# A change to a kernel

A Trainium2 kernel in raw Bass. Each change is traced through the code before it is run; then its result is given, and at the end why.

## The inputs

From the reference program:

~~~python
kernel_name = 'mk_flamingo_gated_d1_seqx_r4_3ae2ac'
~~~

The reference program's inputs, by name, type and shape:

~~~text
x: float32 [8, 512, 256]
ctx_1024: float32 [8, 512, 256]
g_xattn: float32 [1]
g_ffn: float32 [1]
L0_xattn_Wq: float32 [256, 256]
L0_xattn_bq: float32 [256]
L0_xattn_Wk: float32 [256, 256]
L0_xattn_bk: float32 [256]
L0_xattn_Wv: float32 [256, 256]
L0_xattn_bv: float32 [256]
L0_xattn_Wo: float32 [256, 256]
L0_xattn_bo: float32 [256]
L0_ffn_clip_x: float32 [1]
L0_ffn_clip_down: float32 [1]
L0_ffn_w_gate: float32 [704, 256]
L0_ffn_w_up: float32 [704, 256]
L0_ffn_w_down: float32 [256, 704]
~~~

## The kernel

This version passes the check below. Parts that the changes do not touch are left out, as marked.

~~~python
from contextlib import ExitStack
import concourse.bass as bass
from concourse import mybir
F32 = mybir.dt.float32
BF16 = mybir.dt.bfloat16
I16 = mybir.dt.int16
ALU = mybir.AluOpType
ACT = mybir.ActivationFunctionType
AX = mybir.AxisListType
RMAX = bass.bass_isa.ReduceOp.max
P = 128
B, S, D, H = 8, 512, 256, 16
DK = D // H
NC = S // P
DC = D // P
CT = B * P
BANK = 512
I = 704
IC = (I + P - 1) // P
IL = I - (IC - 1) * P
EPS = 1e-5
QMAX = 127.0
MAGIC = 12582912.0
LOWEST = -3.0e38
K_WRITTEN = (0, 1, 2)
Q_WRITTEN = (0, 3, 6)
# ... lines 27 to 31 left out
def row_copies(is_q, c):
    return [(is_q, c, *rows) for rows in (K_COPIED, Q_COPIED)[is_q]]
# ... lines 34 to 36 left out
def copy_rows(sp, k_stack, q_stack, what, k_copied, q_copied):
    is_q, c, dst, src = what
    stack, done = (q_stack, q_copied[c]) if is_q else (k_stack, k_copied[c])
    rows = stack[c].rearrange("h (r d) x -> h r (d x)", d=DK)
    sp.dma_start(rows[:, slice(*dst), :], rows[:, slice(*src), :]).then_inc(done, 16)
def bcast_rows(vec, n):
    return vec.rearrange("(a n) -> a n", a=1).to_broadcast([P, n])
# ... lines 44 to 48 left out
def spin(nc, count, out, weights, moving):
    for _ in range(count):
        nc.tensor.matmul(out, weights, moving, start=True, stop=True)
class Chain:
    def __init__(self, eng, sem):
        self.eng, self.sem, self.n = eng, sem, 0
    def __call__(self, ins):
        self.n += 1
        ins.then_inc(self.sem, 1)
        self.eng.wait_ge(self.sem, self.n)
KRING = 4
PARTS = 3
NT = NC * B
TB = 4
GB = 3
HALF = P // 2
# ... lines 65 to 68 left out
def load_pair(sp, p, k_stack, q_stack, even, odd, both, loaded):
    def rows(tile, stack, h, plan):
# ... lines 71 to 75 left out
    if even is not None:
        rows(even[0:HALF], k_stack, 2 * p, K_MAX_ROWS)
    if both is not None:
        for j in range(2):
            rows(both[j * HALF:(j + 1) * HALF], q_stack, 2 * p + j, Q_MAX_ROWS)
    if odd is not None:
        rows(odd[HALF:P], k_stack, 2 * p + 1, K_MAX_ROWS)
def prepare(nc, sem, x, ctx_in, wq, bq, wk, bk, wv, bv, wg, wu, wd, k_stack, q_stack, keep):
    wT, wd_T, w_scale, wd_row = keep["wT"], keep["wd_T"], keep["w_scale"], keep["wd_row"]
# ... lines 85 to 88 left out
    with ExitStack() as es:
        def sb(name, shape, dt=F32):
            return es.enter_context(nc.sbuf_tensor(name, shape, dt))
# ... lines 92 to 97 left out
        wq_s = sb("wq_s", [P, DC, D])
        wk_s = sb("wk_s", [P, DC, D])
        wv_s = sb("wv_s", [P, DC, D])
        bv_s = sb("bv_s", [P, D])
        rest = sb("rest", [P, UB, BANK])
        parts = sb("parts", [P, GB, 3, CT], BF16)
        wrow = sb("wrow", [P, 2 * IC, D])
        wrq = sb("wrq", [P, 2 * IC, D], BF16)
        wq_p = sb("wq_p", [P, DC, D])
        wk_p = sb("wk_p", [P, DC, D])
# ... lines 108 to 118 left out
        psT = es.enter_context(nc.psum_tensor("psT", [P, 2, BANK], F32))
        psP = es.enter_context(nc.psum_tensor("psP", [P, PSLOTS, BANK], F32))
        psV = es.enter_context(nc.psum_tensor("psV", [P, 2, BANK], F32))
        s = {n: sem(n) for n in (
# ... lines 123 to 126 left out
        x_loaded = [sem(f"x_loaded{i}") for i in range(2)]
        c_loaded = [sem(f"c_loaded{i}") for i in range(2)]
# ... lines 129 to 161 left out
        with nc.Block() as block:
            @block.sync
            def _(sp):
# ... lines 165 to 177 left out
                sp.dma_start(bv_s[:], bcast_rows(bv, D)).then_inc(s["v_w_loaded"], 16)
                load_ctx(1)
                load_x(1)
                for i, w in enumerate((wg, wu)):
                    sp.dma_start(wrow[:, i * IC:i * IC + IC - 1, :],
                                 w[0:(IC - 1) * P, :].rearrange("(c p) n -> p c n", p=P)).then_inc(s["ffn_w_loaded"], 16)
                    for half in range(2):
                        sp.dma_start(wrow[half * IL:(half + 1) * IL, i * IC + IC - 1, :], w[(IC - 1) * P:I, :]
                                     ).then_inc(s["ffn_w_loaded"], 16)
                sp.dma_start(drow, wd.rearrange("(c p) n -> p c n", p=P)).then_inc(s["ffn_w_loaded"], 16)
                for c in range(NC):
# ... lines 189 to 192 left out
                    for g in range(GROUPS):
# ... lines 194 to 203 left out
                        stack, written = ((k_stack, K_WRITTEN), (q_stack, Q_WRITTEN))[m]
                        h0 = dc * (H // DC)
                        for part, r in enumerate(written):
                            sp.dma_start(stack[c, h0:h0 + H // DC, r * DK:(r + 1) * DK, :].rearrange("h d x -> d h x"),
                                         parts[:, u % GB, part, :]).then_inc(stacked[u % GB], 16)
# ... lines 209 to 211 left out
            def _(pool):
# ... lines 213 to 217 left out
                for u in range(NC * UN):
                    g, n = u // 2, u % 2
                    col = slice(n * BANK, (n + 1) * BANK)
# ... lines 221 to 225 left out
                pool.memset(keep["k_first"][HALF:P], 0.0).then_inc(s["k_zeroed"], 1)
# ... lines 227 to 230 left out
            def _(pe):
# ... lines 232 to 252 left out
                def project(c, i):
# ... lines 254 to 263 left out
                    for kc in range(DC):
                        last = nc.tensor.matmul(psP[:, u % PSLOTS, :], w_p[:, kc, dc * P:(dc + 1) * P],
                                                aT[:, kc, n * BANK:(n + 1) * BANK],
                                                start=kc == 0, stop=kc == DC - 1)
                    last.then_inc(s["projected"], 1)
                def project_v(v):
# ... lines 270 to 274 left out
                    for j in range(2):
                        b = 2 * b2 + j
                        for kc in range(DC):
                            last = nc.tensor.matmul(psV[:, v % 2, j * D:(j + 1) * D],
# ... lines 279 to 281 left out
                def turn_weights(t):
# ... lines 283 to 289 left out
                    for dc in range(DC):
# ... lines 291 to 296 left out
                        else:
                            for half in range(2):
                                last = nc.tensor.transpose(turned[half * IL:(half + 1) * IL], drq[:, dc, i:i + IL],
# ... lines 300 to 326 left out
            def _(act):
# ... lines 328 to 330 left out
                def copy_ctx(k):
# ... lines 332 to 336 left out
                    nc.scalar.activation(cT[:, c % 2, w // 2, (w % 2) * BANK:(w % 2 + 1) * BANK],
                                         psT[:, k % 2, :], ACT.Copy).then_inc(s["c_copied"], 1)
                def store_weights(t):
                    act.wait_ge(s["w_turned"], t + 1)
                    if t < 2 * IC:
                        nc.scalar.activation(
                            wT[:, t // IC, :, (t % IC) * P:(t % IC + 1) * P],
                            psT[:, t % 2, :].bitcast(BF16)[:, 0:2 * P].rearrange("p (c n) -> p c n", n=P),
                            ACT.Copy).then_inc(s["w_stored"], 1)
                    else:
                        nc.scalar.activation(wd_T[:, t - 2 * IC, :], psT[:, t % 2, :].bitcast(BF16)[:, 0:D],
                                             ACT.Copy).then_inc(s["w_stored"], 1)
                def second_part(u):
                    g, n = u // 2, u % 2
                    act.wait_ge(s["rest_ready"], u + 1)
                    nc.scalar.activation(parts[:, g % GB, 1, n * BANK:(n + 1) * BANK], rest[:, u % UB, :],
                                         ACT.Copy).then_inc(s["part2_ready"], 1)
                act.wait_ge(s["ones_set"], 1)
                nc.scalar.activation(warm[:], ones[:, 0:B], ACT.Sqrt).then_inc(s["warmed"], 1)
                def permute(w_p, w_s, loaded):
                    act.wait_ge(s[loaded], 16)
                    nc.scalar.activation(w_p[:].rearrange("p c (e d h) -> p (c e) d h", e=DC, d=DK),
                                         w_s[:].rearrange("p c (e h d) -> p (c e) d h", e=DC, d=DK),
                                         ACT.Copy).then_inc(s["w_permuted"], 1)
# ... lines 361 to 365 left out
                for c in range(NC):
                    for i in range(UN):
# ... lines 368 to 374 left out
                        nc.scalar.activation(parts[:, g % GB, 0, n * BANK:(n + 1) * BANK], psP[:, u % PSLOTS, :],
# ... lines 376 to 392 left out
                nc.scalar.activation(wd_row[:], psT[:, 0, 0:D], ACT.Copy).then_inc(s["w_stored"], 1)
            @block.vector
            def _(dve):
                step = Chain(dve, s["chain"])
                def variance(c):
# ... lines 398 to 401 left out
                    step(last)
                    for b in range(B):
                        last = nc.vector.bn_aggr(mv[:, b, :], stats[:, b, :])
                    step(last)
                    nc.vector.tensor_scalar(ve[:], mv[:, :, 1], EPS, None, ALU.add).then_inc(s["var_ready"], 1)
                def normalise(c):
                    xc = xb[:, c % 2]
                    dve.wait_ge(s["root_ready"], c + 1)
                    step(nc.vector.reciprocal(rstd[:], root[:]))
                    step(nc.vector.tensor_tensor(tmp[:], rstd[:], rstd[:], ALU.mult))
                    step(nc.vector.tensor_tensor(tmp[:], tmp[:], ve[:], ALU.mult))
                    step(nc.vector.tensor_scalar(tmp[:], tmp[:], -0.5, 1.5, ALU.mult, ALU.add))
                    step(nc.vector.tensor_tensor(rstd[:], rstd[:], tmp[:], ALU.mult))
                    for b in range(B):
                        last = nc.vector.tensor_scalar(xc[:, b, :], xc[:, b, :], mv[:, b, 0:1], rstd[:, b:b + 1],
                                                       ALU.subtract, ALU.mult)
                    last.then_inc(s["xn_ready"], 1)
                def copy_x(k):
# ... lines 420 to 423 left out
                    nc.vector.tensor_copy(xT[:, c % 2, w // 2, (w % 2) * BANK:(w % 2 + 1) * BANK],
                                          psT[:, k % 2, :]).then_inc(s["x_copied"], 1)
                def store_v(v):
# ... lines 427 to 430 left out
                    for j in range(2):
                        last = nc.vector.tensor_tensor(
                            vpad[:, c, 2 * b2 + j, :].rearrange("p (r e d) -> p r e d", e=3, d=DK)[:, :, 0:3:2, :],
                            psV[:, v % 2, j * D:(j + 1) * D].rearrange("p (r e d) -> p r e d", e=2, d=DK),
                            bv_s[:].rearrange("p (r e d) -> p r e d", e=2, d=DK), ALU.add)
                    last.then_inc(s["v_stored"], 1)
                def weight_steps():
# ... lines 438 to 445 left out
                    for src, _, at, rows, n in regions:
                        last = nc.vector.tensor_reduce(w_max[0:rows, at:at + n], src, AX.X, ALU.max,
# ... lines 448 to 450 left out
                    wstep(nc.vector.tensor_scalar(w_scale[:], w_max[:], 1.0 / QMAX, None, ALU.mult))
                    wstep(nc.vector.reciprocal(w_inv[:], w_scale[:]))
                    for src, _, at, rows, n in regions:
                        for j in range(n):
                            last = nc.vector.tensor_scalar(src[:, j, :], src[:, j, :], w_inv[0:rows, at + j:at + j + 1],
                                                           MAGIC, ALU.mult, ALU.add)
# ... lines 457 to 460 left out
                    for src, dst, at, rows, n in regions:
# ... lines 462 to 465 left out
                    for dc in range(DC):
                        last = nc.vector.tensor_scalar(diag[:, dc, :], ident[:],
                                                       w_scale[:, 2 * IC + dc:2 * IC + dc + 1], None, ALU.mult)
# ... lines 469 to 473 left out
                for c in range(NC):
                    for i in range(UN):
# ... lines 476 to 481 left out
                        nc.vector.scalar_tensor_tensor(
                            out=rest[:, u % UB, :], in0=psP[:, u % PSLOTS, :], scalar=(bk_s, bq_s)[m][:, dc:dc + 1],
                            in1=parts[:, g % GB, 0, n * BANK:(n + 1) * BANK], op0=ALU.add, op1=ALU.subtract
# ... lines 485 to 494 left out
                        for _ in range(weight_pieces(c, i)):
                            next(pieces, None)
                for _ in pieces:
# ... lines 498 to 500 left out
def maxima(nc, sem, k_stack, q_stack, keep):
# ... lines 502 to 505 left out
    RING = 2
    COPIED = NC - 1
    COUPLES = H // 2
    with ExitStack() as es:
        def head_tile(name):
            return es.enter_context(nc.sbuf_tensor(name, [P, NC, CT], BF16))
# ... lines 512 to 518 left out
        even_loaded, odd_loaded = ([sem(f"{n}{i}") for i in range(2)] for n in ("even_loaded", "odd_loaded"))
        scored, copied, direct, updated, tiles_zeroed, folded = (
            sem(n) for n in ("max_scored", "max_copied", "max_direct", "max_updated", "tiles_zeroed", "max_folded"))
        with nc.Block() as block:
            @block.sync
            def _(sp):
# ... lines 525 to 544 left out
            def _(pe):
# ... lines 546 to 569 left out
            def _(pool):
                zeros = (k_odd[0], slice(0, HALF)), (k_even[1], slice(HALF, P)), (k_odd[1], slice(0, HALF))
                for n, (tile, rows) in enumerate(zeros):
                    if n:
                        pool.wait_ge(tiles_zeroed, n)
                    pool.memset(tile[rows], 0.0).then_inc(tiles_zeroed, 1)
            @block.scalar
            def _(act):
                for g in range(H * GROUPS):
                    if g > RING:
                        act.wait_ge(updated, g - RING)
                    for kc in range(COPIED):
                        act.wait_ge(scored, g * NC + (kc + 1))
                        dst = copies[:, g % RING, kc, :] if g else high[:, kc, :]
                        nc.scalar.activation(dst, ps[:, kc, :], ACT.Copy).then_inc(copied, 1)
                nc.scalar.activation(spare[:], keep["zero_w"][:, 0:1], ACT.Exp)
            @block.vector
            def _(dve):
# ... lines 588 to 603 left out
def store_sums(sp, rows_out, out_s, stored, some=range(B)):
    for b in some:
        rows = slice(32 * (b % (B // 2)), 32 * (b % (B // 2) + 1))
        sp.dma_start(rows_out[:, :, b, :].rearrange("a (r p) q -> p (a r) q", p=32),
                     out_s[rows, :].rearrange("p (r b q) -> p r b q", b=2, q=P)[:, :, b // (B // 2), :]).then_inc(stored, 16)
def attend(nc, sem, k_stack, q_stack, out_parts, ffn_small, x_first, x_rest, keep):
# ... lines 610 to 618 left out
    RING = 12
    BLOCKS = 2 * B
# ... lines 621 to 650 left out
    with ExitStack() as es:
        def sb(name, shape, dt=F32):
            return es.enter_context(nc.sbuf_tensor(name, shape, dt))
        e = sb("e", [P, RING, QP, BLOCKS, 2])
        partial = sb("partial", [P, QP, len(GROUPS) + 1, 2])
        summed = sb("summed", [P, P])
# ... lines 657 to 659 left out
        banks.append(es.enter_context(nc.psum_tensor("acc_last", [P, BANK], F32))[:])
        acc, ps, recip_v = banks[0:2] + banks[-2:], banks[2:2 + SCORES], banks[2 + SCORES]
        (scored, exped, sum_done, recip_ready, recip_copied, pool_scaled, dve_scaled, multiplied,
         gathered, shift_set, bo_loaded, bo_split) = (sem(n) for n in ("scored", "exped", "sum_done", "recip_ready",
# ... lines 664 to 667 left out
        def by_pairs(vec, n):
            return vec.rearrange("p (q a i) -> p q a i", a=1, i=2).to_broadcast([P, QP, n, 2])
        with nc.Block() as block:
            @block.sync
            def _(sp):
# ... lines 673 to 701 left out
                sp.dma_start(out_s[:, 0:D], bcast_rows(bo, D)).then_inc(bo_loaded, 16)
# ... lines 703 to 707 left out
                for j, g in enumerate(scalars):
# ... lines 709 to 718 left out
            def _(pe):
                def scores(qc, i, half):
                    kc, h = i // H, i % H
                    n = qc * (2 * STEPS) + 2 * i + half
                    bank = ps[n % SCORES]
                    if half == 0:
# ... lines 725 to 731 left out
                    else:
                        nc.tensor.matmul(bank[:], minus[:], shift_at(qc, kc).to_broadcast([P, HB, P]),
                                         start=True, stop=False, skip_group_check=True)
                    for j in range(HB):
                        b = half * HB + j
# ... lines 737 to 754 left out
                def clear(j):
                    nc.tensor.matmul(acc[j][:], zero_w[:],
                                     zero_w[:, 0:1].to_broadcast([P, BANK]), start=True, stop=False,
                                     skip_group_check=True)
                def chunk(qc, first):
                    for j in range(CHUNK):
                        for half in range(4):
                            scores(qc, 2 * j + half // 2, half % 2)
# ... lines 763 to 777 left out
                for n, p in enumerate(range(ALL_PAIRS - LAG, ALL_PAIRS)):
# ... lines 779 to 784 left out
            def _(act):
                def gather(qc, j):
                    act.wait_ge(multiplied, (qc + 1) * CHUNK - PAIRS + BANK_PAIRS * (j + 1))
                    part = slice(j * BANK, (j + 1) * BANK)
                    nc.scalar.activation(out_s[:, part], acc[j][:], ACT.Copy).then_inc(gathered, 1)
                def chunk(qc, first):
                    for j in range(CHUNK):
# ... lines 792 to 794 left out
                        for half in range(4):
                            n = 4 * p + half
                            act.wait_ge(scored, n + 1)
                            nc.scalar.activation(
                                e_at(p, half * HB, (half + 1) * HB).rearrange("p q z i -> p z q i"),
                                ps[n % SCORES][:].rearrange("p (z q i) -> p z q i", z=HB, i=2),
                                ACT.Exp, scale=DK ** -0.5).then_inc(exped, 1)
                            if preset(n + SCORES - 1):
                                act.wait_ge(exped, n)
                                nc.scalar.activation(ps[(n - 1) % SCORES][:].rearrange("p (b q) -> p b q", q=P),
                                                     shift_at((p + 1) // CHUNK, (p + 1) % CHUNK // PAIRS).to_broadcast([P, HB, P]),
                                                     ACT.Copy, scale=-1.0).then_inc(shift_set, 1)
# ... lines 807 to 820 left out
            def _(pool):
                def split_bias():
                    step = Chain(pool, bo_split)
                    left, parts = out_s[:, 0:D], keep["bo_parts"]
                    mid, low = slice(32, 64), slice(64, 96)
                    pool.wait_ge(bo_loaded, 16)
                    step(nc.gpsimd.tensor_copy(parts[:], left[0:96]))
                    nc.gpsimd.tensor_tensor(left[mid], left[mid], parts[mid], ALU.subtract)
                    step(nc.gpsimd.tensor_tensor(left[low], left[low], parts[low], ALU.subtract))
                    nc.gpsimd.tensor_copy(parts[mid], left[mid])
                    step(nc.gpsimd.tensor_copy(parts[low], left[low]))
                    step(nc.gpsimd.tensor_tensor(left[low], left[low], parts[low], ALU.subtract))
                    step(nc.gpsimd.tensor_copy(parts[low], left[low]))
                pool.memset(keep["ones_w"][:], 1.0 / 32).then_inc(keep["ones_set"], 1)
                split_bias()
                for p in range(ALL_PAIRS):
# ... lines 837 to 840 left out
                    part = e_at(p, 0, share)
                    nc.gpsimd.tensor_tensor(part, part, by_pairs(recip[:, r % 2, :], share), ALU.mult
                                            ).then_inc(pool_scaled, 1)
            @block.vector
            def _(dve):
                def scale(p):
# ... lines 847 to 850 left out
                    part = e_at(p, share, BLOCKS)
                    nc.vector.tensor_tensor(part, part, by_pairs(recip_v[:, (r % 2) * P:(r % 2 + 1) * P], BLOCKS - share),
                                            ALU.mult).then_inc(dve_scaled, 1)
# ... lines 854 to 858 left out
                def invert(r, n):
                    done = groups_before(r + 1) + r
                    dve.wait_ge(sum_done, done)
                    nc.vector.tensor_reduce(summed[:].rearrange("p (q i) -> p q i", i=2),
# ... lines 863 to 867 left out
                    nc.vector.reciprocal(recip[:, r % 2, :], summed[:]).then_inc(recip_ready, 1)
# ... lines 869 to 871 left out
                for r in range(NC * NC):
                    for k, (p, n) in enumerate(groups(r)):
                        if r:
                            if k == 0:
                                dve.wait_ge(sum_done, groups_before(r) + r)
                            if p % PAIRS < PAIRS - 1:
                                for i in range(n):
                                    scale(p + i - PAIRS)
                                if p % PAIRS + n == PAIRS - 1:
                                    scale(p + n - PAIRS)
                        add_up(p, n, k)
                    invert(r, len(list(groups(r))))
                for p in range(ALL_PAIRS - PAIRS, ALL_PAIRS):
                    scale(p)
def project_item(nc, n, bank, keep):
    ones_w, bo_parts, oT, wo_s = keep["ones_w"], keep["bo_parts"], keep["oT"], keep["wo_s"]
    c, b2 = n // (B // 2), n % (B // 2)
    nc.tensor.matmul(bank[:], ones_w[:], bo_parts[:].rearrange("p (a d) -> p a d", a=1).to_broadcast([PARTS * 32, 2, D]),
                     start=True, stop=False, skip_group_check=True)
    for j in range(2):
        b = 2 * b2 + j
        for m in range(DC):
            last = nc.tensor.matmul(bank[:, j * D:(j + 1) * D], oT[:, c, m, b * P:(b + 1) * P], wo_s[:, m, :],
                                    start=False, stop=m == DC - 1, skip_group_check=True)
    last.then_inc(keep["y_ready"], 1)
def ffn(nc, sem, x, out_parts, out, keep):
    wd_T, w_scale, wd_row = keep["wd_T"], keep["w_scale"], keep["wd_row"]
    gates, oT, hs = keep["gates"], keep["oT"], keep["hs"]
    o_v = out.rearrange("b (c p) d -> c p b d", p=P)
    NB = NT // TB
    PAIRS = B // 2
    PAIR_ITEMS = 2 * IC - 1
    ITEMS = NB // 2 * PAIR_ITEMS
    def first_item(n):
        return n // 2 * PAIR_ITEMS + (n % 2) * (IC - 1)
    def items_of(n):
        return range(first_item(n), first_item(n + 1))
    def tile_of(k):
        i = k % PAIR_ITEMS
        return i if i < IC - 1 else IC - 1 if i == IC - 1 else i - IC
    def readers_end(n):
        return n // 2 * PAIR_ITEMS + (PAIR_ITEMS if n % 2 else IC)
    with ExitStack() as es:
        def sb(name, shape, dt=F32):
            return es.enter_context(nc.sbuf_tensor(name, shape, dt))
# ... lines 917 to 919 left out
        tanh_g = sb("tanh_g", [P, 2])
        clip = sb("clip", [P, 2])
        x2 = sb("x2", [P, NT, D])
        xn = sb("xn", [P, NT, D])
        xmax = sb("xmax", [P, NB])
        amax = sb("amax", [P, 4])
        x_scale = sb("x_scale", [P, 3])
        h_scale = sb("h_scale", [P, 3])
        hmax = sb("hmax", [P, NB // 2 * PAIR_ITEMS // 2])
        gscale = sb("gscale", [P, 2 * IC])
        row = sb("row", [P, D])
        s = {n: sem("f_" + n) for n in (
            "exp_ready", "tanh_ready", "y_scaled", "x2_ready", "shift_ready",
            "xn_ready", "var_ready", "root_ready", "xmax_ready", "xmax_all", "rounded", "xn_turned",
            "xqT_ready", "gu_ready", "sil_ready", "u_ready", "h_dve", "h_pool", "hmax_ready", "hmax_turned", "top_ready", "ones_row_set", "id_f", "hmax_all", "h_rounded",
            "hq_ready", "down_ready", "down_used", "sum_ready", "chain1", "chain2")}
        x_loaded = keep["x_loaded"]
        written = sem("f_written")
        turning, psX = keep["turning"], keep["psX"]
        def turn(pe, n, m):
            if n >= NB:
# ... lines 941 to 943 left out
            for k in range(TB):
                last = nc.tensor.transpose(psX[:, m, k * P:(k + 1) * P], xn[:, n * TB + k, m * P:(m + 1) * P], ident_f[:])
            last.then_inc(s["xn_turned"], 1)
        with keep["projecting"] as e1:
            def sb1(name, shape, dt=F32):
                return e1.enter_context(nc.sbuf_tensor(name, shape, dt))
# ... lines 950 to 957 left out
            psS = e1.enter_context(nc.psum_tensor("psS", [P, 4, BANK // 4], F32))
            ve, tmp, newton = psS[:, 0, 0:NT], psS[:, 1, 0:NT], psS[:, 2, 0:NT]
            with nc.Block() as block:
                @block.sync
                def _(sp):
# ... lines 963 to 969 left out
                def _(pool):
                    add_identity(pool, ident_f[:], 1.0, s["id_f"])
                    for n in range(NT // 2):
                        c = n // PAIRS
                        t = slice(2 * n, 2 * n + 2)
# ... lines 975 to 977 left out
                        b = slice(2 * n - c * B, 2 * n - c * B + 2)
                        given = keep["x_rest"][:, c - 1, b, :] if c else keep["x_first"][:, b, :]
                        nc.gpsimd.tensor_tensor(x2[:, t, :], xn[:, t, :], given, ALU.add).then_inc(s["x2_ready"], 1)
# ... lines 981 to 983 left out
                def _(pe):
# ... lines 985 to 998 left out
                    spin(nc, 3, psY[:, 0, :], wT[:, 0, 0, 0:P], wT[:, 0, 0, 0:BANK])
                @block.scalar
                def _(act):
                    act.wait_ge(keep["small_loaded"], 16 * 5)
                    nc.scalar.activation(tanh_g[:], gates[:, 0:2], ACT.Tanh).then_inc(s["tanh_ready"], 1)
                    nc.scalar.activation(minus_exp[:], gates[:, 2:4], ACT.Exp, scale=-1.0).then_inc(s["exp_ready"], 1)
                    act.wait_ge(s["tanh_ready"], 1)
                    def scaled(n):
                        act.wait_ge(keep["y_ready"], n + 1)
                        nc.scalar.activation(xn[:, 2 * n:2 * n + 2, :],
                                             psY[:, n % SLOTS, :].rearrange("p (a d) -> p a d", a=2), ACT.Copy,
                                             scale=tanh_g[:, 0:1]).then_inc(s["y_scaled"], 1)
                    def root_of(c):
                        act.wait_ge(s["var_ready"], c + 1)
                        t = slice(c * B, (c + 1) * B)
                        nc.scalar.activation(root[:, t], ve[:, t], ACT.Sqrt).then_inc(s["root_ready"], 1)
                    def normal(n):
                        act.wait_ge(s["shift_ready"], n // 2 + 1)
                        for k in range(n * TB, (n + 1) * TB):
                            ins = nc.scalar.activation(xn[:, k, :], x2[:, k, :], ACT.Identity, scale=rstd[:, k:k + 1],
                                                       bias=nbias[:, k:k + 1])
                        ins.then_inc(s["xn_ready"], 1)
                    for c in range(NC):
                        for b2 in range(PAIRS):
                            scaled(c * PAIRS + b2)
# ... lines 1024 to 1030 left out
                    normal(NB - 2)
                    nc.scalar.activation(spare[:], tanh_g[:, 0:1], ACT.Silu)
                @block.vector
                def _(dve):
                    step = Chain(dve, s["chain1"])
                    def statistics(n):
# ... lines 1037 to 1039 left out
                        step(ins)
                    def variance(c):
                        for t in range(c * B, (c + 1) * B):
                            ins = nc.vector.bn_aggr(mv[:, t, :], stats[:, t, :])
                        step(ins)
                        t = slice(c * B, (c + 1) * B)
                        nc.vector.tensor_scalar(ve[:, t], mv[:, t, 1], EPS, None, ALU.add).then_inc(s["var_ready"], 1)
                    def scale_and_shift(c):
                        t = slice(c * B, (c + 1) * B)
                        dve.wait_ge(s["root_ready"], c + 1)
                        step(nc.vector.reciprocal(rstd[:, t], root[:, t]))
                        step(nc.vector.tensor_tensor(tmp[:, t], ve[:, t], rstd[:, t], ALU.mult))
                        step(nc.vector.scalar_tensor_tensor(out=tmp[:, t], in0=tmp[:, t], scalar=-0.5, in1=rstd[:, t],
                                                            op0=ALU.mult, op1=ALU.mult))
                        step(nc.vector.scalar_tensor_tensor(out=newton[:, t], in0=tmp[:, t], scalar=1.5, in1=rstd[:, t],
                                                            op0=ALU.add, op1=ALU.mult))
                        nc.vector.tensor_copy(rstd[:, t], newton[:, t])
                        nc.vector.scalar_tensor_tensor(out=nbias[:, t], in0=mv[:, t, 0], scalar=-1.0, in1=newton[:, t],
                                                       op0=ALU.mult, op1=ALU.mult).then_inc(s["shift_ready"], 1)
                    def maximum(n):
                        if n < NB - 1:
                            dve.wait_ge(s["xn_ready"], n + 1)
                        return nc.vector.tensor_reduce(xmax[:, n:n + 1], xn[:, n * TB:(n + 1) * TB, :], AX.XY, ALU.max,
                                                       apply_absolute_value=True)
                    for c in range(NC):
# ... lines 1065 to 1069 left out
                        if c == NC - 1:
                            dve.wait_ge(s["exp_ready"], 1)
                            step(nc.vector.tensor_scalar(clip[:], minus_exp[:], 1.0, None, ALU.add))
                            step(nc.vector.reciprocal(clip[:], clip[:]))
                            scale_and_shift(c)
                        if c:
                            step(maximum(2 * c - 2))
                            step(maximum(2 * c - 1))
                    for k in range((NB - 1) * TB, NT):
                        ins = nc.vector.tensor_scalar(xn[:, k, :], x2[:, k, :], mv[:, k, 0:1], rstd[:, k:k + 1],
                                                      ALU.subtract, ALU.mult)
                    step(ins)
                    step(maximum(NB - 1))
                    step(maximum(NB - 2))
                    nc.vector.tensor_reduce(amax[:, 0:1], xmax[:], AX.X, ALU.max).then_inc(s["xmax_ready"], 1)
                    dve.wait_ge(s["xmax_all"], 1)
                    step(nc.vector.tensor_tensor(x_scale[:, 0:1], clip[:, 0:1], amax[:, 1:2], ALU.mult))
                    step(nc.vector.tensor_scalar(x_scale[:, 1:2], x_scale[:, 0:1], 1.0 / QMAX, None, ALU.mult))
                    step(nc.vector.reciprocal(x_scale[:, 2:3], x_scale[:, 1:2]))
                    step(nc.vector.tensor_scalar(gscale[:], w_scale[:, 0:2 * IC], x_scale[:, 1:2], None, ALU.mult))
        GB, UB, SB = 2, 4, 6
        POOL_I = (1, 3, 5, 7, 9)
        with ExitStack() as e2:
            xi = e2.enter_context(nc.sbuf_tensor("xi", [P, 2, DC, BANK], I16))
            xqT = e2.enter_context(nc.sbuf_tensor("xqT", [P, 2, DC, BANK], BF16))
            sil = e2.enter_context(nc.sbuf_tensor("sil", [P, SB, BANK], F32))
            up = e2.enter_context(nc.sbuf_tensor("up", [P, 2, BANK], F32))
            ones_row = e2.enter_context(nc.sbuf_tensor("ones_row", [1, P], F32))
            top = e2.enter_context(nc.sbuf_tensor("top", [1, 1], F32))
            psG = e2.enter_context(nc.psum_tensor("psG", [P, GB, BANK], F32))
# ... lines 1100 to 1106 stand in the diff
            def wait_product(eng, k):
                dve_n, pool_n = counts(k + 1)
                eng.wait_ge(s["h_dve"], dve_n)
                if pool_n:
                    eng.wait_ge(s["h_pool"], pool_n)
            def wait_up(pe, k):
                if by_pool(k):
                    pe.wait_ge(s["u_ready"], counts(k + 1)[1])
                else:
                    pe.wait_ge(s["h_dve"], counts(k + 1)[0])
            with nc.Block() as block:
                @block.scalar
                def _(act):
                    def rounds(n, m):
                        if n >= NB:
                            return
                        if n >= 2 and m == 0:
                            act.wait_ge(s["xqT_ready"], n - 1)
                        act.wait_ge(s["xn_turned"], DC * n + m + 1)
                        nc.scalar.activation(xi[:, n % 2, m], psX[:, m], ACT.Copy, scale=x_scale[:, 2:3]
                                             ).then_inc(s["rounded"], 1)
                    rounds(0, 0)
                    rounds(0, 1)
                    for n in range(NB):
                        for i, k in enumerate(items_of(n)):
# ... lines 1132 to 1135 left out
                            nc.scalar.activation(sil[:, k % SB, :], psG[:, k % GB, :], ACT.Silu,
                                                 scale=gscale[:, j:j + 1]).then_inc(s["sil_ready"], 1)
                            if by_pool(k):
# ... lines 1139 to 1141 left out
                                nc.scalar.activation(up[:, m % 2, :], psU[:, k % UB, :], ACT.Copy,
                                                     scale=gscale[:, IC + j:IC + j + 1]).then_inc(s["u_ready"], 1)
# ... lines 1144 to 1158 left out
                def _(dve):
                    def integers(n):
# ... lines 1161 to 1163 left out
                        nc.vector.tensor_scalar(xqT[:, n % 2], xi[:, n % 2], -QMAX - 1.0, QMAX, ALU.max, ALU.min
                                                ).then_inc(s["xqT_ready"], 1)
                    def part_max(part):
                        wait_product(dve, 2 * part + 1)
                        return nc.vector.tensor_reduce(hmax[:, part:part + 1], hs[:, 2 * part:2 * part + 2], AX.XY, ALU.max,
                                                       apply_absolute_value=True)
                    step = Chain(dve, s["chain2"])
                    integers(0)
                    for n in range(NB):
                        for i, k in enumerate(items_of(n)):
                            j = tile_of(k)
                            if not by_pool(k):
                                dve.wait_ge(s["sil_ready"], k + 1)
                                nc.vector.scalar_tensor_tensor(
                                    out=hs[:, k, :], in0=psU[:, k % UB, :],
                                    scalar=gscale[:, IC + j:IC + j + 1], in1=sil[:, k % SB, :],
                                    op0=ALU.mult, op1=ALU.mult).then_inc(s["h_dve"], 1)
                            if i == (2 if n else 4) and n + 1 < NB:
                                integers(n + 1)
                            if k % 2 and k > 1:
                                part_max(k // 2 - 1)
                    step(part_max(ITEMS // 2 - 1))
                    nc.vector.tensor_reduce(amax[:, 2:3], hmax[:], AX.X, ALU.max).then_inc(s["hmax_ready"], 1)
                    dve.wait_ge(s["hmax_turned"], 1)
                    nc.vector.tensor_reduce(top[:], turned_max[0:1, 0:P], AX.X, ALU.max).then_inc(s["top_ready"], 1)
                    dve.wait_ge(s["hmax_all"], 1)
# ... lines 1190 to 1196 stand in the diff
                    for k in range(ITEMS):
                        if by_pool(k):
                            m = counts(k)[1]
                            pool.wait_ge(s["u_ready"], m + 1)
                            nc.gpsimd.tensor_tensor(hs[:, k, :], up[:, m % 2, :], sil[:, k % SB, :],
                                                    ALU.mult).then_inc(s["h_pool"], 1)
                @block.tensor
                def _(pe):
                    spin(nc, 4, psG[:, 1, :], wT[:, 0, 0, 0:P], wT[:, 0, 0, 0:BANK])
                    for n in range(NB):
                        pe.wait_ge(s["xqT_ready"], n + 1)
                        for i, k in enumerate(items_of(n)):
                            if n == 0 and i in (1, 2):
                                turn(pe, 1, i - 1)
                            elif n == 0 and i == 4:
                                turn(pe, 2, 0)
                            elif n == 1 and i == 0:
                                turn(pe, 2, 1)
                            elif n == 1 and i in (2, 4):
                                turn(pe, 3, i // 4)
                            elif n > 1 and i in (1, 3):
                                turn(pe, n + 2, i // 3)
                            j = tile_of(k)
                            if k >= GB:
                                pe.wait_ge(s["sil_ready"], k - GB + 1)
                            for w, dst, slot in ((0, psG, k % GB), (1, psU, k % UB)):
                                if w == 1 and k >= UB:
                                    wait_up(pe, k - UB)
                                for half in range(2 if j == IC - 1 else 1):
                                    rows = slice(half * IL, (half + 1) * IL) if j == IC - 1 else slice(0, P)
                                    for m in range(DC):
                                        last = nc.tensor.matmul(
                                            dst[rows, slot, :], wT[:, w, m, j * P + rows.start:j * P + rows.stop],
                                            xqT[:, half if j == IC - 1 else n % 2, m, :], start=m == 0, stop=m == DC - 1)
                            last.then_inc(s["gu_ready"], 1)
                    pe.wait_ge(s["rounded"], DC * NB)
                    spin(nc, 12, psX[:, 1, :], wT[:, 0, 0, 0:P], wT[:, 0, 0, 0:BANK])
                    pe.wait_ge(s["ones_row_set"], 1)
                    pe.wait_ge(s["hmax_ready"], 1)
                    nc.tensor.matmul(turned_max[0:1, 0:P], amax[:, 2:3], ident_f[:], start=True, stop=True
                                     ).then_inc(s["hmax_turned"], 1)
                    pe.wait_ge(s["top_ready"], 1)
                    nc.tensor.matmul(spread_max[:, 0:1], ones_row[:], top[:], start=True, stop=True
                                     ).then_inc(s["hmax_all"], 1)
        turning.close()
        with ExitStack() as e3:
            RING = 2 * PAIR_ITEMS
            hq = e3.enter_context(nc.sbuf_tensor("hq", [P, RING, BANK], BF16))
            hi = e3.enter_context(nc.sbuf_tensor("hi", [P, PAIR_ITEMS, BANK], I16))
            def halves(n):
                a, z = readers_end(n - 1) if n else 0, readers_end(n)
# ... lines 1248 to 1260 stand in the diff
                @block.vector
                def _(dve):
                    def clipped(a, z, conversions):
                        dve.wait_ge(s["h_rounded"], conversions)
# ... lines 1265 to 1325 stand in the diff
    keep_wT = nc.dram_tensor("keep_wT", [P, 2, DC, IC * P], BF16, kind="Internal").ap()
    out_parts = nc.dram_tensor("out_parts", [NC, D, B, P], F32, kind="Internal").ap()
    with ExitStack() as ctx:
        def sem(name):
            return ctx.enter_context(nc.semaphore(name))
        def sb(name, shape, dt):
            return ctx.enter_context(nc.sbuf_tensor(name, shape, dt))
        V_LEN = (H // 2) * 3 * DK
        sizes = (("qs", H * CT // 2), ("vpad", NC * B * V_LEN), ("ks", KRING * CT // 2), ("out_s", 4 * BANK))
        arena = sb("arena", [P, NT // TB * IC * BANK], F32)
        at, piece = 0, {}
        for name, size in sizes:
            piece[name] = arena[:, at:at + size]
            at += size
        assert at <= NT // TB * IC * BANK
        tokens = piece["qs"].rearrange("p (m i b d) -> p m i b d", m=2, i=2, d=D)
        keep = {
            "wd_T": sb("wd_T", [P, IC, D], BF16),
            "w_scale": sb("w_scale", [P, 2 * IC + DC], F32),
            "wd_row": sb("wd_row", [P, D], F32),
            "wo_s": sb("wo_s", [P, DC, D], F32),
            "bo_parts": sb("bo_parts", [PARTS * 32, D], BF16),
            "gates": sb("gates", [P, 4], F32),
            "ones_w": sb("ones_w", [PARTS * 32, P], BF16),
            "ones_set": sem("ones_w_set"),
            "y_ready": sem("y_ready"),
# ... lines 1352 to 1355 left out
            "xb": tokens[:, 0], "cb": tokens[:, 1],
# ... lines 1357 to 1359 left out
            "k_first": piece["qs"][:, 0:B * D].bitcast(BF16).rearrange("p (c x) -> p c x", c=NC),
            "q_first": piece["qs"][:, 2 * B * D:3 * B * D].bitcast(BF16).rearrange("p (c x) -> p c x", c=NC),
            "hs": arena[:].rearrange("p (k x) -> p k x", x=BANK),
            "k_loaded": [sem(f"k_loaded{i}") for i in range(KRING)],
            "q_loaded": [sem(f"q_loaded{h}") for h in range(H)],
            "o_loaded": [sem(f"o_loaded{c}") for c in range(NC)],
            "small_loaded": sem("small_loaded"),
            "wT_dram": keep_wT,
            "x_rest": piece["vpad"][:, 0:(NC - 1) * B * D].rearrange("p (c b d) -> p c b d", c=NC - 1, d=D),
            "x_first": piece["ks"].rearrange("p (b d) -> p b d", d=D),
            "x_loaded": [sem(f"x_again{c}") for c in range(NC)],
            "stored": sem("stored"),
        }
        with ExitStack() as att:
# ... lines 1374 to 1376 left out
            keep["stacked"] = [sem(f"stacked{i}") for i in range(GB)]
            keep["first_loaded"] = sem("first_loaded")
            keep["k_copied"] = [sem(f"k_copied{c}") for c in range(NC)]
            keep["q_copied"] = [sem(f"q_copied{c}") for c in range(NC)]
            keep["wT_saved"], keep["wT_loaded"] = sem("wT_saved"), sem("wT_loaded")
            turned_weights = ExitStack()
            keep["wT"] = turned_weights.enter_context(nc.sbuf_tensor("wT", [P, 2, DC, IC * P], BF16))
            prepare(nc, sem, x, ctx_in, wq, bq, wk, bk, wv, bv, wg, wu, wd, k_stack, q_stack, keep)
            maxima(nc, sem, k_stack, q_stack, keep)
            turned_weights.close()
            keep["turning"], keep["projecting"] = ExitStack(), ExitStack()
            keep["psX"] = keep["turning"].enter_context(nc.psum_tensor("psX", [P, DC, BANK], F32))
            keep["psY"] = keep["projecting"].enter_context(nc.psum_tensor("psY", [P, SCORES + 2, BANK], F32))
            attend(nc, sem, k_stack, q_stack, out_parts, (wo, bo, g_x, g_f, clip_x, clip_d),
                   x[:, 0:P, :].rearrange("b p d -> p b d"), x[:, P:S, :].rearrange("b (c p) d -> c p b d", p=P), keep)
        ffn(nc, sem, x, out_parts, out, keep)
# ... lines 1393 to 1395 left out
def kernel(**inputs):
# ... lines 1397 to 1406 left out
    out = nc.dram_tensor("out_dram", (B, S, D), F32, kind="ExternalOutput").ap()
# ... lines 1408 to 1410 left out
~~~

## The check

Each version is built for the chip and then run in the instruction-level simulator with its race detector on. The run must end, and the outputs must be finite and agree with the reference within bounds. A version can fail by a data race, a semaphore race, a deadlock, NaN or inf, wrong values, a read of memory that it has not written, or a refusal by the build. The simulator fills memory that was never written with NaN and refuses most reads of bytes that still belong to an earlier tile.

## Change 1, to the kernel above

~~~diff
--- before.py
+++ after.py
@@ -1100,7 +1100,7 @@
             psU = e2.enter_context(nc.psum_tensor("psU", [P, UB, BANK], F32))
             turned_max, spread_max = (psX[:, i, :] for i in range(2))
             def by_pool(k):
-                return k % PAIR_ITEMS in POOL_I
+                return k % PAIR_ITEMS in POOL_I and k != ITEMS - 2
             def counts(k):
                 pool_n = sum(by_pool(i) for i in range(k))
                 return k - pool_n, pool_n
@@ -1190,7 +1190,6 @@
                     step(nc.vector.tensor_tensor(h_scale[:, 0:1], clip[:, 1:2], spread_max[:, 0:1], ALU.mult))
                     step(nc.vector.tensor_scalar(h_scale[:, 1:2], h_scale[:, 0:1], 1.0 / QMAX, None, ALU.mult))
                     step(nc.vector.reciprocal(h_scale[:, 2:3], h_scale[:, 1:2]))
-                    step(nc.vector.tensor_scalar(row[:], wd_row[:], h_scale[:, 1:2], tanh_g[:, 1:2], ALU.mult, ALU.mult))
                 @block.gpsimd
                 def _(pool):
                     pool.memset(ones_row[:], 1.0).then_inc(s["ones_row_set"], 1)
@@ -1248,13 +1247,24 @@
                 return ((a, a + IC // 2), (a + IC // 2, z))
             def in_ring(a, z, size):
                 return slice(a % size, a % size + z - a)
+            def tokens(t):
+                return slice(t * P, (t + 1) * P)
+            LAST_SLOT = 0
+            def place(n, t0, t1):
+                slot = LAST_SLOT if n == NB - 1 and t0 == TB - 1 else n % 4
+                return psD[:, slot, t0 * D:t1 * D]
+            ENDS = ((0, 2), (2, 3), (3, 4))
+            row_ready = sem("f_row_ready")
             psD = e3.enter_context(nc.psum_tensor("psD", [P, 4, 2 * BANK], F32))
             with nc.Block() as block:
                 @block.scalar
                 def _(act):
-                    for n in range(NB):
+                    for t in range(TB):
+                        nc.scalar.activation(hi[:, 0:IC, tokens(t)], hs[:, 0:IC, tokens(t)], ACT.Copy,
+                                             scale=h_scale[:, 2:3]).then_inc(s["h_rounded"], 1)
+                    for n in range(1, NB):
                         if n >= 2:
-                            act.wait_ge(s["hq_ready"], n - 1)
+                            act.wait_ge(s["hq_ready"], TB + n - 2)
                         for a, z in halves(n):
                             nc.scalar.activation(hi[:, in_ring(a, z, PAIR_ITEMS)], hs[:, a:z], ACT.Copy,
                                                  scale=h_scale[:, 2:3]).then_inc(s["h_rounded"], 1)
@@ -1265,61 +1275,70 @@
                         return nc.vector.tensor_scalar(hq[:, in_ring(a, z, RING)], hi[:, in_ring(a, z, PAIR_ITEMS)], -QMAX - 1.0, QMAX,
                                                        ALU.max, ALU.min)
                     HALF = TB // 2
-                    def scaled(n, half):
-                        if half == 0:
-                            dve.wait_ge(s["down_ready"], n + 1)
-                        t = slice(n * TB + HALF * half, n * TB + HALF * (half + 1))
+                    def scaled(n, part, t0, t1):
+                        if part == 0 or n == NB - 1:
+                            dve.wait_ge(s["down_ready"], n + part + 1 if n == NB - 1 else n + 1)
+                        t = slice(n * TB + t0, n * TB + t1)
                         nc.vector.tensor_tensor(
-                            xn[:, t, :], psD[:, n % 4, half * BANK:(half + 1) * BANK].rearrange("p (t d) -> p t d", d=D),
-                            row[:].rearrange("p (a d) -> p a d", a=1).to_broadcast([P, HALF, D]), ALU.mult
+                            xn[:, t, :], place(n, t0, t1).rearrange("p (t d) -> p t d", d=D),
+                            row[:].rearrange("p (a d) -> p a d", a=1).to_broadcast([P, t1 - t0, D]), ALU.mult
                         ).then_inc(s["down_used"], 1)
-                    def summed(n, half):
-                        dve.wait_ge(s["down_used"], 2 * n + half + 1)
-                        t = slice(n * TB + HALF * half, n * TB + HALF * (half + 1))
+                    def summed(n, part, t0, t1):
+                        dve.wait_ge(s["down_used"], 2 * n + part + 1)
+                        t = slice(n * TB + t0, n * TB + t1)
                         nc.vector.tensor_tensor(xn[:, t, :], xn[:, t, :], x2[:, t, :], ALU.add).then_inc(s["sum_ready"], 1)
-                    for n in range(NB):
-                        (a, middle), (_, z) = halves(n)
-                        if n == 0:
-                            clipped(a, middle, 1)
-                            a = middle
+                    for t in range(TB):
+                        dve.wait_ge(s["h_rounded"], t + 1)
+                        nc.vector.tensor_scalar(hq[:, 0:IC, tokens(t)], hi[:, 0:IC, tokens(t)], -QMAX - 1.0, QMAX,
+                                                ALU.max, ALU.min).then_inc(s["hq_ready"], 1)
+                    nc.vector.tensor_scalar(row[:], wd_row[:], h_scale[:, 1:2], tanh_g[:, 1:2], ALU.mult, ALU.mult
+                                            ).then_inc(row_ready, 1)
+                    for n in range(1, NB):
+                        (a, _), (_, z) = halves(n)
                         if n >= 4:
                             dve.wait_ge(s["down_ready"], n - 3)
-                        clipped(a, z, 2 * n + 2).then_inc(s["hq_ready"], 1)
-                        if n:
-                            scaled(n - 1, 0)
-                            scaled(n - 1, 1)
-                            summed(n - 1, 0)
-                            summed(n - 1, 1)
-                    scaled(NB - 1, 0)
-                    summed(NB - 1, 0)
-                    scaled(NB - 1, 1)
-                    summed(NB - 1, 1)
+                        clipped(a, z, TB + 2 * n).then_inc(s["hq_ready"], 1)
+                        if n == 1:
+                            dve.wait_ge(row_ready, 1)
+                        for half in range(2):
+                            scaled(n - 1, half, half * HALF, (half + 1) * HALF)
+                        for half in range(2):
+                            summed(n - 1, half, half * HALF, (half + 1) * HALF)
+                    for part, (t0, t1) in enumerate(ENDS):
+                        scaled(NB - 1, part, t0, t1)
+                        summed(NB - 1, part, t0, t1)
                 @block.tensor
                 def _(pe):
                     spin(nc, 6, psD[:, 3, 0:BANK], wd_T[:, 0, 0:P], wd_T[:, 0:2, :])
                     for n in range(NB):
-                        pe.wait_ge(s["hq_ready"], n + 1)
+                        if n:
+                            pe.wait_ge(s["hq_ready"], TB + n)
                         if n >= 4:
                             pe.wait_ge(s["down_used"], 2 * (n - 3))
                         for t in range(TB):
+                            if n == 0:
+                                pe.wait_ge(s["hq_ready"], t + 1)
+                            if (n, t) == (NB - 1, TB - 1):
+                                pe.wait_ge(s["down_used"], 2 * (LAST_SLOT + NB // 2 + 1))
                             for j in range(IC - 1):
                                 k = (halves(n)[0][0] + j) % RING
-                                nc.tensor.matmul(psD[:, n % 4, t * D:(t + 1) * D], hq[:, k, t * P:(t + 1) * P],
+                                nc.tensor.matmul(place(n, t, t + 1), hq[:, k, t * P:(t + 1) * P],
                                                  wd_T[:, j, :], start=j == 0, stop=False)
                             rows = slice(n % 2 * IL, (n % 2 + 1) * IL)
                             k = (n // 2 * PAIR_ITEMS + IC - 1) % RING
-                            last = nc.tensor.matmul(psD[:, n % 4, t * D:(t + 1) * D], hq[rows, k, t * P:(t + 1) * P],
+                            last = nc.tensor.matmul(place(n, t, t + 1), hq[rows, k, t * P:(t + 1) * P],
                                                     wd_T[rows, IC - 1, :], start=False, stop=True)
-                        last.then_inc(s["down_ready"], 1)
+                            if t + 1 == TB or n == NB - 1 and t:
+                                last.then_inc(s["down_ready"], 1)
                 @block.sync
                 def _(sp):
                     for n in range(NB):
-                        for half in range(2):
-                            sp.wait_ge(s["sum_ready"], 2 * n + half + 1)
-                            c, b0 = n * TB // B, n * TB % B + 2 * half
-                            t = n * TB + 2 * half
-                            sp.dma_start(o_v[c, :, b0:b0 + 2, :], xn[:, t:t + 2, :]).then_inc(written, 16)
-                    sp.wait_ge(written, 16 * 2 * NB)
+                        for part, (t0, t1) in enumerate(ENDS if n == NB - 1 else ((0, 2), (2, 4))):
+                            sp.wait_ge(s["sum_ready"], 2 * n + part + 1)
+                            c, b0 = n * TB // B, n * TB % B
+                            sp.dma_start(o_v[c, :, b0 + t0:b0 + t1, :], xn[:, n * TB + t0:n * TB + t1, :]
+                                         ).then_inc(written, 16)
+                    sp.wait_ge(written, 16 * (2 * NB + 1))
 def flamingo_block(nc, x, ctx_in, g_x, g_f, wq, bq, wk, bk, wv, bv, wo, bo, clip_x, clip_d, wg, wu, wd, out):
     k_stack = nc.dram_tensor("k_stack", [NC, H, P, CT], BF16, kind="Internal").ap()
     q_stack = nc.dram_tensor("q_stack", [NC, H, P, CT], BF16, kind="Internal").ap()
~~~

### Trace

1. The hunks, with NB=8, TB=4, IC=6, IL=64, PAIR_ITEMS=11, ITEMS=44, RING=22, D=256.
- Hunk 1: `by_pool` drops k=42; touches `counts`, `h_dve`, `h_pool`, `u_ready`, `psU`, `up`.
- Hunk 2: removes the `row` write from the e2 vector block.
- Hunk 3: adds `tokens`, `place`, `ENDS`, `row_ready`; ACT rounds group 0 in four token pieces; shifts its `hq_ready` wait.
- Hunk 4: DVE clips group 0 in four pieces, writes `row`, finishes group 7 in three parts; PE puts tile (7,3) in `psD` slot 0; SP stores 17 pieces.

2. Does moving item 42 to DVE break the counts? 42 % 11 = 9, so it was a pool item. `counts` is built from `by_pool`, so the totals become `h_dve` 25 and `h_pool` 19. `part_max(21)` calls `wait_product(dve, 43)`: `counts(44)` = (25, 19), both reachable. At k=43 `part_max(20)` needs `counts(42)`, met by items DVE issued earlier. DVE reads `psU` slot 2 after `sil_ready >= 43`, the same guard every DVE item has. The last `wait_up` is for item 39, and no later item reuses slot 2. The ACT waits at lines 1132-1141 are left out. The printed counts agree.

3. Who writes `row`, and from what? The new DVE instruction reads `wd_row`, `h_scale[:, 1:2]` and `tanh_g[:, 1:2]`. `h_scale` was written under `step` in the earlier block, where the reciprocal remains the last chained instruction. Both pointer scalars are fp32 in SBUF from partition 0. The first reader is `scaled(0, 0)`, behind `dve.wait_ge(row_ready, 1)` at n=1, which gives the same-engine read-after-write its semaphore. No wait left with the removed line except its own chain step.

4. ACT on `hi`. `readers_end` gives 6, 11, 17, 22, 28, 33, 39, 44. Group 0 covers items 0:6, equal to `0:IC`; the four token pieces fill columns 0:512, and `h_rounded` reaches 4. After group n it stands at 4+2n, matching `clipped(a, z, TB + 2 * n)`: 6 at n=1, 18 at n=7. Group 1 writes `hi` slots 6:11, disjoint from 0:6. Group 2 writes items 11:17, slots 0:6, after `hq_ready >= 4`, which is the fourth piece of group 0 having read them. Group 3 waits 5 (clip of group 1, slots 6:11); group 7 waits 9 (clip of group 5). Each overwrite follows its reader.

5. `hq` and `hq_ready`. The count is t+1 after piece t, then 4+n after group n; only DVE increments it. PE at n=0 waits `t + 1` and reads only within `hq[:, 0:6, t*P:(t+1)*P]`, which is piece t. Later pieces write other columns. PE at n≥1 waits `TB + n`. Group 1 also reads slot 5, written in full by count 4. Ring reuse: group 4 overwrites slots 0:6 after `down_ready >= 1`. Slot 5 is also read by PE group 1 (`k = 0*11 + 5`). Is that read ordered? In iteration n=2 DVE ran `scaled(1, 0)`, which waits `down_ready >= 2`, earlier on the same queue. Likewise group 6 overwriting slot 16 follows `scaled(3, 0)` waiting 4. That closes it.

6. `down_ready`. The condition parses as `t + 1 == TB or (n == NB - 1 and t)`. Groups 0 to 6 increment once each, giving 7. Group 7 increments at t=1, 2, 3, giving 8, 9, 10. `scaled(7, part)` waits `n + part + 1` = 8, 9, 10. Part 0 covers tiles 0:2, part 1 tile 2, part 2 tile 3; matmuls complete in program order per the Trainium skill, "TensorE: Matmul & The Clock Gate". Data-wise the waits match.

7. PSUM banks in group 7. A slot is 1024 fp32 = 4096 bytes = two banks; tiles 0,1 lie in the first bank (columns 0:512), tiles 2,3 in the second.
- After t=1, DVE reads slot 3 columns 0:512 while PE writes tile 2 in slot 3 columns 512:768: different banks.
- After t=2, DVE reads slot 3 second bank while PE writes `place(7, 3, 4)` = `psD[:, 0, 768:1024]`, slot 0 second bank: different banks. `place(7, 2, 3)` has t0=2 and stays in slot 3.
- PE could also write tile 2 while DVE reads group 6 in slot 2: different banks.
- Slot 0 was last used by group 4. PE waits `down_used >= 2 * (0 + 4 + 1)` = 10. `down_used` is 2n+2 after both halves of group n, so 10 means group 4's second half has been read out. The write follows the read.
- `scaled(7, 2)` reads columns 768:1024 of slot 0 after count 10; PE has nothing further.
The Trainium skill, "PSUM — Partial Sum Buffer", makes the bank and quadrant the unit of collision, and no bank is shared here.

8. Written bits. Tile (7,3) opens with `start=j == 0`, clearing slot 0's second bank bits and overwriting its columns; no other group is open there. Within a bank, tile t's group ends before tile t+1 starts, and clearing bits leaves data intact.

9. Slot reuse for n≥4: `down_used >= 2 * (n - 3)` gives 2 at n=4 (group 0 read) and 8 at n=7 (group 3 read, slot 3). The `spin` into slot 3 precedes everything on PE.

10. Can the new wait deadlock? Count 10 comes from DVE iteration n=5, needing `down_ready >= 5`, given long before. DVE iteration 7 clips group 7 after `down_ready >= 4` and `h_rounded >= 18`, then scales group 6 at count 7. PE group 7 needs `hq_ready >= 11`, given by that clip. At n=1 DVE clips before waiting on `down_ready >= 1`, and PE group 0 needs only the four pieces. No cycle forms.

11. `summed` and the stores. `down_used` is 14 after group 6; parts of group 7 give 15, 16, 17, and `summed` waits `14 + part + 1`. `sum_ready` follows the same numbers and SP waits 15, 16, 17. For n=7: c=3, b0=4; pieces are batches 4:6, 6:7, 7:8 from `xn` tiles 28:30, 30, 31. Shapes match, `[P, 1, D]` included. DMAs total 14+3 = 17, and `16 * (2 * NB + 1)` = 272 waits for all of them.

12. Operands and space. The pieces are `[P, 6, 128]` three-dimensional patterns in SBUF with the dtypes used before. `scaled` has one PSUM input. PSUM and SBUF sizes are unchanged; one semaphore is added, and the total cannot be formed from the printed lines.

13. Weighing. Every shifted count matches its producer, and no fault emerges. The riskiest new access is PE's write of tile (7,3) into slot 0's second bank, closed by `pe.wait_ge(s["down_used"], 2 * (LAST_SLOT + NB // 2 + 1))`. The version is expected to pass.

Verdict before the run: it passes the check (chance of passing: 90 in 100).

### Result

The version passed the check. It also gave the right result on a Trainium2 chip.

## Why change 1 passed

A near version failed with a data race:

~~~text
PsumBankConflict: PSUM bank conflict (core 0): DVE READ(psD) and the earlier PE WRITE(psD) both use PSUM bank 7, partitions 0-31, and nothing orders them: the earlier instruction is PE instruction #5888 and engine DVE is only synchronized with PE instructions through #5883.
Prior Instruction I-13072 :  PE Matmult out=[dt.float32@psD_set+3840:[[4096, 128], [1, 256]]] in=[dt.bfloat16@wd_T_set+1024:[[1536, 128], [1, 256]], dt.bfloat16@hq_set+11136:[[11264, 128], [1, 128]]] start_tensor_calc=False stop_tensor_calc=False tile_size=(128, 128) tile_position=(0, 0) 
[cut]
~~~

From that version to this one:

~~~diff
--- before.py
+++ after.py
@@ -1250,4 +1250,8 @@
             def tokens(t):
                 return slice(t * P, (t + 1) * P)
+            LAST_SLOT = 0
+            def place(n, t0, t1):
+                slot = LAST_SLOT if n == NB - 1 and t0 == TB - 1 else n % 4
+                return psD[:, slot, t0 * D:t1 * D]
             ENDS = ((0, 2), (2, 3), (3, 4))
             row_ready = sem("f_row_ready")
@@ -1277,5 +1281,5 @@
                         t = slice(n * TB + t0, n * TB + t1)
                         nc.vector.tensor_tensor(
-                            xn[:, t, :], psD[:, n % 4, t0 * D:t1 * D].rearrange("p (t d) -> p t d", d=D),
+                            xn[:, t, :], place(n, t0, t1).rearrange("p (t d) -> p t d", d=D),
                             row[:].rearrange("p (a d) -> p a d", a=1).to_broadcast([P, t1 - t0, D]), ALU.mult
                         ).then_inc(s["down_used"], 1)
@@ -1315,11 +1319,13 @@
                             if n == 0:
                                 pe.wait_ge(s["hq_ready"], t + 1)
+                            if (n, t) == (NB - 1, TB - 1):
+                                pe.wait_ge(s["down_used"], 2 * (LAST_SLOT + NB // 2 + 1))
                             for j in range(IC - 1):
                                 k = (halves(n)[0][0] + j) % RING
-                                nc.tensor.matmul(psD[:, n % 4, t * D:(t + 1) * D], hq[:, k, t * P:(t + 1) * P],
+                                nc.tensor.matmul(place(n, t, t + 1), hq[:, k, t * P:(t + 1) * P],
                                                  wd_T[:, j, :], start=j == 0, stop=False)
                             rows = slice(n % 2 * IL, (n % 2 + 1) * IL)
                             k = (n // 2 * PAIR_ITEMS + IC - 1) % RING
-                            last = nc.tensor.matmul(psD[:, n % 4, t * D:(t + 1) * D], hq[rows, k, t * P:(t + 1) * P],
+                            last = nc.tensor.matmul(place(n, t, t + 1), hq[rows, k, t * P:(t + 1) * P],
                                                     wd_T[rows, IC - 1, :], start=False, stop=True)
                             if t + 1 == TB or n == NB - 1 and t:
~~~

The weak place is the split finish of group 7. `ENDS` has DVE read tile 2 at `down_ready >= 9`, while PE goes straight on to tile 3. A `psD` slot is 1024 fp32, two banks, so tiles 2 and 3 share a bank. The Trainium skill, "PSUM — Partial Sum Buffer", gives the rule: two engines on one bank and quadrant collide, even at different columns.

The near version wrote tile (7,3) to `psD[:, n % 4, t * D:(t + 1) * D]`. The message's write I-13072 is at `psD_set+3840`, which is 3·1024 + 768: slot 3, tile 3, bank 7. The DVE read is cut off, but the code fixes it as `scaled(7, 1, 2, 3)`, columns 512:768 of slot 3: group 3's reads of bank 7 end before PE passes `down_used >= 8`, and `scaled(7, 2, 3, 4)` waits for `down_ready >= 10`, after all of tile 3.

The old code had the same addresses, but `last.then_inc(s["down_ready"], 1)` came once per group, after all four tiles.

`place` sends tile (7,3) to `psD[:, 0, 768:1024]`, away from DVE's read. Group 4 last used that slot, and `pe.wait_ge(s["down_used"], 2 * (LAST_SLOT + NB // 2 + 1))`, a wait for 10, names the end of its read-out. The earlier `hq_ready >= 11` wait implies this too, since DVE waited for `down_used >= 10` in `summed(4, 1, 2, 4)` before that clip. A version with `place` but without the wait: not run.

The trace in hindsight. Step 7 decided it: it put tiles 2 and 3 in one bank and showed `place` moving tile (7,3) to slot 0, which is the collision the near version hit. Step 2 is wrong in one clause: `counts(42)` is (23, 19), so `part_max(20)` also waits for `h_pool >= 19`, which Pool gives with item 40, not DVE; the wait is still reachable. Step 13 credits the `down_used` wait, while the near run points to the move by `place` as the protection; the wait covers the reuse of slot 0. Step 2 rested on left-out ACT waits, and step 12 left the semaphore total open. The pass settles these for this build.

To carry over. When a change lets DVE read part of a PSUM accumulator before PE has finished the group, convert each early read and each remaining matmul output into a bank number and quadrant; different columns of one bank and quadrant still collide. Where a tile is moved to another slot, find that slot's last reader and the wait that covers it.
